# A change to a kernel

A Trainium2 kernel in raw Bass. Each change is traced through the code before it is run; then its result is given, and at the end why.

## The inputs

From the reference program:

~~~python
kernel_name = 'mk_hybrid_d2_jaxref_r8_d91d5f'
~~~

The reference program's inputs, by name, type and shape:

~~~text
L0_attn_a_x: float32 [32, 256, 128]
L0_attn_a_Wq: float32 [128, 128]
L0_attn_a_bq: float32 [128]
L0_attn_a_Wk: float32 [128, 128]
L0_attn_a_bk: float32 [128]
L0_attn_a_Wv: float32 [128, 128]
L0_attn_a_bv: float32 [128]
L0_attn_a_rel_emb: float32 [16, 511]
L0_attn_b_qkv_w: float32 [384, 128]
L0_attn_b_qkv_b: float32 [384]
L0_attn_b_out_w: float32 [128, 128]
L0_attn_b_out_b: float32 [128]
L0_ffn_Wg: float32 [8, 128]
L0_ffn_ln_scale: float32 [8, 128]
L0_ffn_ln_bias: float32 [8, 128]
L0_ffn_W1: float32 [8, 128, 32]
L0_ffn_b1: float32 [8, 32]
L0_ffn_W2: float32 [8, 32, 128]
L0_ffn_b2: float32 [8, 128]
L1_attn_a_Wq: float32 [128, 128]
L1_attn_a_bq: float32 [128]
L1_attn_a_Wk: float32 [128, 128]
L1_attn_a_bk: float32 [128]
L1_attn_a_Wv: float32 [128, 128]
L1_attn_a_bv: float32 [128]
L1_attn_a_Wo: float32 [128, 128]
L1_attn_a_bo: float32 [128]
L1_attn_a_rel_emb: float32 [257, 8]
L1_attn_b_w_qkv: float32 [3072, 128]
L1_attn_b_w_out: float32 [128, 1024]
L1_ffn_w_shared_in: float32 [128, 256]
L1_ffn_w_shared_out: float32 [128, 128]
L1_ffn_w1_shared: float32 [128, 256]
L1_ffn_w2: float32 [8, 128, 128]
L1_ffn_w_gate: float32 [128, 8]
L1_ffn_gate_bias: float32 [8]
~~~

## The kernel

This version passes the check below. Parts that the changes do not touch are left out, as marked.

~~~python
import numpy as np
import concourse.bass as bass
from concourse import mybir
from contextlib import ExitStack
F32 = mybir.dt.float32
BF16 = mybir.dt.bfloat16
ALU = mybir.AluOpType
ACT = mybir.ActivationFunctionType
AX = mybir.AxisListType
P = 128
D = 128
SEQ = 256
TPB = SEQ // P
NH = 16
DH = D // NH
PAD = 8
VW = 32
GH = P // VW
NG = NH // GH
NTERM = 6
# ... lines 21 to 24 left out
def chain(engine, sem, base):
    done = [0]
    def step(instruction):
        done[0] += 1
        instruction.then_inc(sem, 1)
    def settle(but=0):
        engine.wait_ge(sem, base + (done[0] - but))
    return step, settle, lambda: done[0]
def core(nc, ctx, n_batches):
    tiles = TPB * n_batches
    sb = lambda name, shape: ctx.enter_context(nc.sbuf_tensor(name, shape, F32))
    return {
# ... lines 37 to 42 left out
        "ident": sb("ident", [P, P]),
        "psum": ctx.enter_context(nc.psum_tensor("banks", [P, 8, 512], F32)),
    }
def load_steps(c, ctx, x_dram, ident_dram):
# ... lines 47 to 49 left out
    sem = nc.alloc_semaphore
    x_loaded = [sem(f"x_loaded{k}") for k in range(n_chunks)]
    ident_loaded, zeroed, stats_done, moments_done = sem("ident_loaded"), sem("zeroed"), sem("l_stats"), sem("l_mom")
    stats = ctx.enter_context(nc.sbuf_tensor("l_stats_sb", [P, 8, 6], F32))
    def issue(sp):
# ... lines 55 to 57 left out
        sp.dma_start(c["ident"][:, :], ident_dram).then_inc(ident_loaded, 16)
# ... lines 59 to 86 left out
def rstd_steps(c, tag, double):
    nc = c["nc"]
    chain_sem, root_in, root_out = (nc.alloc_semaphore(tag + n) for n in ("r_chain", "r_in", "r_out"))
# ... lines 90 to 94 left out
    def take_rstd(dve):
        step, settle, steps = chain(dve, chain_sem, 0)
# ... lines 97 to 121 left out
def store_stage(c, out_dram):
    nc = c["nc"]
    with nc.cleanup_on_exit(), ExitStack() as ctx:
        stored = nc.alloc_semaphore("stored")
# ... lines 126 to 134 left out
def later(n, by=1):
    return not isinstance(n, int) or n >= by
def each_pair(engine, count, unit):
    for u in range(2):
        unit(u, u)
    with engine.Fori(1, count // 2) as pair:
        for u in range(2):
            unit(pair * 2 + u, u)
def normalise(engine, c, xh, n, scale, tiles=TPB):
    for t in range(tiles):
        tile = bass.ds(n * tiles + t, 1)
        ins = engine.tensor_scalar(xh[:, t, :], c["x"][:, tile, :].rearrange("p a d -> p (a d)"),
                                      c["moments"][:, tile, 0], scale[:, tile], ALU.subtract, ALU.mult)
    return ins
def normalise_by_pool(pool, nc, c, xh, n, scale, centred, tiles=TPB):
    here = bass.ds(n * tiles, tiles)
    wide = lambda t: t.rearrange("p (t o) -> p t o", o=1).broadcast_to([P, tiles, D])
    nc.gpsimd.tensor_tensor(xh[:, :, :], c["x"][:, here, :], wide(c["moments"][:, here, 0]), ALU.subtract).then_inc(centred, 1)
    pool.wait_ge(centred, n + 1)
    return nc.gpsimd.tensor_tensor(xh[:, :, :], xh[:, :, :], wide(scale[:, here]), ALU.mult)
MEASURE_STEPS = 2
def updater(c, ctx, tag, tiles=TPB):
    nc = c["nc"]
    sb = lambda name, shape: ctx.enter_context(nc.sbuf_tensor(tag + name, shape, F32))
# ... lines 159 to 162 left out
    def measure(dve, n, step, settle, part):
        if part == 0:
# ... lines 165 to 167 left out
        elif part == 1:
# ... lines 169 to 175 left out
            nc.vector.tensor_scalar(c["moments"][:, bass.ds(n * tiles, tiles), :], fresh_moments[:, :, :], 0.0, None,
                                    ALU.add).then_inc(measured, 1)
            dve.wait_ge(measured, n + 1)
    def close(dve, n, step, settle, delta):
        add(n, delta)
        dve.wait_ge(summed, n + 1)
        for part in range(3):
            measure(dve, n, step, settle, part)
    return fresh, summed, added, add, measure, close
def attention_bias_stage(c, w, x_dram, ident_dram):
# ... lines 186 to 207 stand in the diff
        att = sb("att", [P, TPB, D])
        fresh, summed, added, add, measure, close = updater(c, ctx, "a_")
# ... lines 210 to 223 stand in the diff
        @block.sync
        def _(sp):
            issue_loads(sp)
            for dst, src in ((wq, w["wq"]), (wk, w["wk"]), (wv, w["wv"]), (bv, w["bv"]), (bqk, w["bqk"])):
                sp.dma_start(dst[:, :], src).then_inc(weights, 16)
            for g in range(NG):
# ... lines 230 to 268 stand in the diff
            act.wait_ge(weights, 16 * 5)
            nc.scalar.mul(bqk[:, 0:1], bqk[:, 0:1], scale).then_inc(bq_ready, 1)
            def copy_xt(n, u):
                act.wait_ge(xt_ps, n + 1)
# ... lines 273 to 300 stand in the diff
                    act.wait_ge(f_ps, n)
                nc.scalar.activation(ot[:, g, :], ps_o[:, g % 2, (g // 2) * SEQ:(g // 2 + 1) * SEQ],
# ... lines 303 to 330 stand in the diff
            take_moments(dve)
            take_rstd(dve)
            def norm(n):
                if later(n):
                    dve.wait_ge(xt_ps, n)
                normalise(nc.vector, c, xh, n, c["rstd"]).then_inc(xh_done, 1)
            def copy_v(n, u):
                dve.wait_ge(v_ps, n + 1)
                if later(n, 2):
                    dve.wait_ge(av_done, NG * (n - 1))
                nc.vector.tensor_tensor(va[:, u, :, :, 0:DH],
                                        ps_v.rearrange("p (t h d) -> p t h d", t=TPB, h=NH),
                                        bvb, ALU.add).then_inc(v_sb, 1)
            bvb = bv[:, :].rearrange("p (o h d) -> p o h d", o=1, h=NH).broadcast_to([P, TPB, NH, DH])
            def maxima(n, s):
# ... lines 346 to 365 stand in the diff
                step(nc.vector.reciprocal(rec[:, :], outs[:, :, DH]))
                settle()
                nc.vector.tensor_tensor(att[:, :, :].rearrange("p t (h d) -> p (t h) d", d=DH), outs[:, :, 0:DH],
                                                rec[:, :].rearrange("p (a o) -> p a o", o=1).broadcast_to([P, TPB * NH, DH]), ALU.mult).then_inc(f_done, 1)
            def finish(n, step, settle):
                dve.wait_ge(f_done, n + 1)
                close(dve, n, step, settle, att[:, :, :])
            def batch(n, u):
# ... lines 374 to 381 stand in the diff
                        divide(n - 1, step, settle)
                    if s == 5 and later(n):
                        dve.wait_ge(f_done, n)
                        add(n - 1, att[:, :, :])
                    if s in (6, 7, 8) and later(n):
                        dve.wait_ge(summed, n)
                        measure(dve, n - 1, step, settle, s - 6)
                    if s == 12:
                        copy_v(n + 1, 1 - u)
            norm(0)
# ... lines 392 to 398 stand in the diff
                group = bias[:, g * GH:(g + 1) * GH]
                nc.vector.tensor_scalar(group, group, -1.0, None, ALU.mult).then_inc(bias_neg, 1)
            dve.wait_ge(bias_neg, NG)
            maxima(0, 0)
            maxima(0, 1)
            each_pair(dve, c["batches"], batch)
            last = c["batches"] - 1
            step, settle, steps = chain(dve, dve_chain, last * 3)
            divide(last, step, settle)
            finish(last, step, settle)
        @block.tensor
        def _(pe):
            def transpose_x(n):
                pe.wait_ge(xh_done, n + 1)
                if later(n):
                    pe.wait_ge(xt_sb, n)
                    pe.wait_ge(v_sb, n - 1 if later(n, 2) else n)
                if later(n, 3):
                    pe.wait_ge(f_done, n - 2)
                for t in range(TPB):
                    ins = nc.tensor.transpose(ps_xt[:, t * P:(t + 1) * P], xh[:, t, :], c["ident"][:, :])
                ins.then_inc(xt_ps, 1)
            def project_qk(n, u):
                pe.wait_ge(xt_sb, n + 1)
                if later(n):
                    pe.wait_ge(qk_sb, n)
                nc.tensor.matmul(ps_qk[:, 0:SEQ], wq[:, :], xt[:, u], start=True, stop=True)
                nc.tensor.matmul(ps_qk[:, SEQ:2 * SEQ], wk[:, :], xt[:, u], start=True, stop=True).then_inc(qk_ps, 1)
            def project_v(n, u):
                if later(n):
                    pe.wait_ge(v_sb, n)
                    pe.wait_ge(xt_sb, n + 2)
                if later(n, 2):
                    pe.wait_ge(f_done, n - 1)
                for t in range(TPB):
                    ins = nc.tensor.matmul(ps_v[:, t * P:(t + 1) * P], xt[:, u, t * P:(t + 1) * P], wv[:, :], start=True, stop=True)
                ins.then_inc(v_ps, 1)
# ... lines 436 to 442 stand in the diff
                    ins = nc.tensor.matmul(ps_s[:, s % 2, qt * SEQ:(qt + 1) * SEQ], stack[:, u, 0, s, qt * P:(qt + 1) * P],
# ... lines 444 to 460 stand in the diff
                    pe.wait_ge(o_done, n * NG + g - 1)
                for kt in range(TPB):
                    for j in range(GH):
                        ins = nc.tensor.matmul(ps_o[j * VW:(j + 1) * VW, g % 2, (g // 2) * SEQ:(g // 2 + 1) * SEQ],
                                               va[:, u, kt, g * GH + j, :], pt[:, g % 2, j, kt, :],
                                               start=kt == 0, stop=kt == TPB - 1, tile_position=(0, j * VW))
                ins.then_inc(av_done, 1)
            def transpose_out(n):
                pe.wait_ge(o_done, NG * (n + 1))
                pe.wait_ge(xt_sb, n + 3)
                pe.wait_ge(qk_sb, n + 3)
                pe.wait_ge(v_sb, n + 2)
                for t in range(TPB):
                    for g in range(NG):
                        ins = nc.tensor.transpose(ps_f[:, t, g * P:(g + 1) * P], ot[:, g, t * P:(t + 1) * P], c["ident"][:, :])
                ins.then_inc(f_ps, 1)
            def batch(n, u):
                for s in range(NH):
                    scores(n, u, s + 3) if s + 3 < NH else scores(n + 1, 1 - u, s + 3 - NH)
                    transpose_p(n, s)
                    if s == 1 and later(n):
                        values(n - 1, 1 - u, NG - 1)
                    if s == 3 and later(n):
                        transpose_out(n - 1)
                    if s == 5:
                        transpose_x(n + 2)
                    if s == 7:
                        project_qk(n + 2, u)
                    if s == 11:
                        project_v(n + 1, 1 - u)
                    if s in (5, 9, 13):
                        values(n, u, (s - 5) // 4)
            pe.wait_ge(ident_loaded, 16)
            transpose_x(0)
            pe.wait_ge(weights, 16 * 5)
            project_qk(0, 0)
# ... lines 497 to 503 stand in the diff
            last = c["batches"] - 1
            values(last, last % 2, NG - 1)
            transpose_out(last)
CH = 64
NC = NH * CH // P
NPIECE = 12
def causal_attention_stage(c, w):
    nc = c["nc"]
    scale = -1.0 / float(np.sqrt(CH))
    DEPTH = 4
    with nc.cleanup_on_exit(), ExitStack() as ctx:
        sb = lambda name, shape, dt=F32: ctx.enter_context(nc.sbuf_tensor("c_" + name, shape, dt))
        sem = lambda n: nc.alloc_semaphore("c_" + n)
# ... lines 517 to 522 left out
        sc, prob = sb("sc", [P, DEPTH, P + SEQ]), sb("prob", [P, DEPTH, P + SEQ])
        nmax = sb("nmax", [P, DEPTH, TPB])
        total, share = sb("total", [P, DEPTH, TPB]), sb("share", [P, DEPTH, TPB])
        pt = sb("pt", [P, 4, P + SEQ])
        ot = sb("ot", [P, NC, SEQ])
        fresh, summed, added, add, measure, close = updater(c, ctx, "c_")
        ps_s, ps_t, ps_o, ring = c["psum"][:, 0:2], c["psum"][:, 2:4], c["psum"][:, 4:6], c["psum"][:, 6:8]
# ... lines 530 to 532 left out
        weights, dve_chain = (sem(n) for n in ("weights", "dve_chain"))
        xh_done, xt_ps, xt_sb, piece_ps, act_pieces, dve_pieces = (
            sem(n) for n in ("xh_done", "xt_ps", "xt_sb", "piece_ps", "act_pieces", "dve_pieces"))
        passed, passed_pool, s_ready, m_done, e_done, inverted, n_done, t_done, ce_done, co_done, av_done, o_done, y_ps = (
            sem(n) for n in ("passed", "passed_pool", "s_ready", "m_done", "e_done", "inverted", "n_done", "t_done", "ce_done",
                             "co_done", "av_done", "o_done", "y_ps"))
# ... lines 539 to 549 left out
        def _(pool):
            def divide(n, s):
                at = s % DEPTH
                pool.wait_ge(inverted, n * NH + s + 1)
                pool.sem_inc(passed_pool, 1)
                for t, span in SPAN:
                    ins = nc.gpsimd.tensor_scalar(prob[:, at, span], prob[:, at, span], 0.0, share[:, at, t:t + 1],
                                                  ALU.add, ALU.mult)
                ins.then_inc(n_done, 1)
            def batch(n, u):
                for s in range(NH):
                    divide(n, s)
            each_pair(pool, c["batches"], batch)
        def copy_piece(copy, n, u, i):
            bank = piece_bank(i)
            if i < 8:
# ... lines 566 to 568 left out
                return nc.scalar.activation(q[:, u, two, :].rearrange("p c t -> p (c t)"), bank, ACT.Copy, scale=scale)
# ... lines 570 to 572 left out
        def _(act):
            take_roots(act)
            def copy_xt(n):
                act.wait_ge(xt_ps, n + 1)
                if later(n):
                    act.wait_ge(piece_ps, NPIECE * n)
                nc.scalar.activation(xt[:, :], ps_xt, ACT.Copy).then_inc(xt_sb, 1)
            def piece(n, u, i):
                act.wait_ge(piece_ps, NPIECE * n + i + 1)
                if i == 0 and later(n, 2):
                    act.wait_ge(s_ready, NC * (n - 1))
                if i == 8 and later(n, 2):
                    act.wait_ge(av_done, NC * (n - 1))
                copy_piece(lambda out, in_: nc.scalar.activation(out, in_, ACT.Copy), n, u, i).then_inc(act_pieces, 1)
            def exps(n, s):
                h, at = n * NH + s, s % DEPTH
                act.wait_ge(m_done, h + 1)
                if s >= DEPTH or later(n):
                    act.wait_ge(t_done, h + 1 - DEPTH)
                for t, span in SPAN:
                    ins = nc.scalar.activation(prob[:, at, span], sc[:, at, span], ACT.Exp, bias=nmax[:, at, t:t + 1],
                                               scale=-1.0, accum_out=total[:, at, t:t + 1])
                ins.then_inc(e_done, 1)
            def copy_pt(n, s):
                act.wait_ge(t_done, n * NH + s + 1)
                if s >= 4 or later(n):
                    act.wait_ge(av_done, n * NC + s // 2 - 1)
                nc.scalar.activation(pt[:, s % 4, :], ps_t[:, s % 2, 0:P + SEQ], ACT.Copy).then_inc(co_done, 1)
            def copy_out(n, pr):
                act.wait_ge(av_done, n * NC + pr + 1)
                if pr == 0 and later(n):
                    act.wait_ge(y_ps, n)
                nc.scalar.activation(ot[:, pr, :], ps_o[:, pr % 2, 0:SEQ], ACT.Copy).then_inc(o_done, 1)
# ... lines 606 to 610 left out
            def batch(n, u):
                for pr in range(NC):
                    if pr >= 1:
                        copy_out(n, pr - 1)
                    elif later(n):
                        copy_out(n - 1, NC - 1)
                    exps(n, 2 * pr + 2) if pr + 1 < NC else exps(n + 1, 0)
                    copy_pt(n, 2 * pr + 1)
                    if pr == 0:
                        copy_xt(n + 1)
                    exps(n, 2 * pr + 3) if pr + 1 < NC else exps(n + 1, 1)
                    for i in AT_PAIR[pr]:
                        if i % 2 == 0:
                            piece(n + 1, 1 - u, i)
# ... lines 625 to 627 left out
        def _(dve):
            take_rstd(dve)
            def norm(n):
                if later(n):
                    dve.wait_ge(xt_ps, n)
                normalise(nc.vector, c, xh, n, c["rstd"]).then_inc(xh_done, 1)
            def piece(n, u, i):
                dve.wait_ge(piece_ps, NPIECE * n + i + 1)
                if i == 1 and later(n, 2):
                    dve.wait_ge(s_ready, NC * (n - 1))
                if i == 9 and later(n, 2):
                    dve.wait_ge(av_done, NC * (n - 1))
                copy_piece(nc.vector.tensor_copy, n, u, i).then_inc(dve_pieces, 1)
            def maxima(n, s):
                h, at = n * NH + s, s % DEPTH
                dve.wait_ge(s_ready, n * NC + s // 2 + 1)
                if s >= DEPTH or later(n):
                    dve.wait_ge(e_done, h + 1 - DEPTH)
                dve.sem_inc(passed, 1)
# ... lines 647 to 651 left out
                ins.then_inc(m_done, 1)
            def invert(n, s):
                at = s % DEPTH
# ... lines 655 to 658 left out
            def copy_pt(n, s):
                dve.wait_ge(t_done, n * NH + s + 1)
                if s >= 4 or later(n):
                    dve.wait_ge(av_done, n * NC + s // 2 - 1)
                nc.vector.tensor_copy(pt[:, s % 4, :], ps_t[:, s % 2, 0:P + SEQ]).then_inc(ce_done, 1)
# ... lines 664 to 675 left out
            def batch(n, u):
                step, settle, steps = chain(dve, dve_chain, (n - 1) * 2)
                for pr in range(NC):
                    following = [(n, 2 * pr + 2), (n, 2 * pr + 3)] if pr + 1 < NC else [(n + 1, 0), (n + 1, 1)]
                    maxima(*following[0])
                    copy_pt(n, 2 * pr)
                    maxima(*following[1])
                    if pr == 1 and later(n):
                        add_result(n - 1)
                    invert(*following[0])
                    for i in AT_PAIR[pr]:
                        if i % 2:
                            piece(n + 1, 1 - u, i)
                    if pr in (2, 3, 4) and later(n):
                        dve.wait_ge(summed, n)
                        measure(dve, n - 1, step, settle, pr - 2)
                    if pr == 6:
                        norm(n + 2)
                    invert(*following[1])
            each_pair(dve, c["batches"], batch)
            last = c["batches"] - 1
            step, settle, steps = chain(dve, dve_chain, last * 2)
# ... lines 698 to 702 left out
        def _(pe):
# ... lines 704 to 708 left out
                    ins = nc.tensor.transpose(ps_xt[:, t * P:(t + 1) * P], xh[:, t, :], c["ident"][:, :])
                ins.then_inc(xt_ps, 1)
            def piece(n, i):
# ... lines 712 to 716 left out
                if i < 8:
                    for j in range(2):
                        at = (i // 2 * 2 + j) * P
# ... lines 720 to 742 left out
                    ins = nc.tensor.transpose(ps_t[:, s % 2, i * P:(i + 1) * P], prob[:, s % DEPTH, i * P:(i + 1) * P], c["ident"][:, :])
# ... lines 744 to 775 left out
            def batch(n, u):
                for pr in range(NC):
                    for j in range(2):
                        transpose_p(n, 2 * pr + j)
                    if pr == 0:
                        transpose_x(n + 1)
                    for i in AT_PAIR[pr]:
                        piece(n + 1, i)
                    if pr == 0 and later(n):
                        project_out(n - 1)
                    scores(n, u, pr + 2) if pr + 2 < NC else scores(n + 1, 1 - u, pr + 2 - NC)
                    values(n, u, pr)
# ... lines 788 to 790 left out
def gated_expert_stage(c, w, tag, out_dram=None):
# ... lines 792 to 795 left out
    with nc.cleanup_on_exit(), ExitStack() as ctx:
        sb = lambda name, shape, dt=F32: ctx.enter_context(nc.sbuf_tensor(tag + name, shape, dt))
        sem = lambda n: nc.alloc_semaphore(tag + n)
# ... lines 799 to 804 left out
        logit, prob, left, cand, pick1, pick2 = (sb(n, [P, BT, NE]) for n in ("logit", "prob", "left", "cand", "pick1", "pick2"))
        weight = sb("weight", [P, 2, BT, NE])
        peak, total = sb("peak", [P, BT]), sb("total", [P, BT])
        fresh, summed, added, add, measure, close = updater(c, ctx, tag, BT)
        ps_xt, ps_ab, ps_r, ps_so = c["psum"][:, 0], c["psum"][:, 1:3], c["psum"][:, 3:7], c["psum"][:, 7]
        ps_logit = ps_xt[:, 0:BT * NE].rearrange("p (t e) -> p t e", e=NE)
        weights, stored, rstd_done, centred, dve_chain, gate_chain = (
            sem(n) for n in ("weights", "stored", "rstd_done", "centred", "dve_chain", "gate_chain"))
        xh_done, xt_ps, xt_sb, logit_ps, logit_sb, exp_in, exp_out, ab_ps, gate_sb, hid_done, so_ps, r_ps, r_used, weighed = (
            sem(n) for n in ("xh_done", "xt_ps", "xt_sb", "logit_ps", "logit_sb", "exp_in", "exp_out", "ab_ps", "gate_sb",
                             "hid_done", "so_ps", "r_ps", "r_used", "weighed"))
# ... lines 816 to 838 left out
                    ins = nc.tensor.transpose(ps_xt[:, t * P:(t + 1) * P], xh[:, t, :], c["ident"][:, :])
# ... lines 840 to 922 left out
        def _(dve):
# ... lines 924 to 988 left out
            def unit(n, u):
                step, settle, steps = chain(dve, dve_chain, n * (4 * 7 + MEASURE_STEPS))
# ... lines 991 to 1003 left out
BT = 4
BTOK = BT * P
NE = 8
# ... lines 1007 to 1019 left out
def expert_stage(c, w, tag):
    nc = c["nc"]
    blocks = c["tiles"] // BT
    with nc.cleanup_on_exit(), ExitStack() as ctx:
        sb = lambda name, shape, dt=F32: ctx.enter_context(nc.sbuf_tensor(tag + name, shape, dt))
        sem = lambda n: nc.alloc_semaphore(tag + n)
# ... lines 1026 to 1037 left out
        fresh, summed, added, add, measure, close = updater(c, ctx, tag, BT)
# ... lines 1039 to 1042 left out
        weights, rstd_done, centred, fold_ps, ready, w_chain, dve_chain = (
            sem(n) for n in ("weights", "rstd_done", "centred", "fold_ps", "ready", "w_chain", "dve_chain"))
        xh_done, xt_ps, xt_sb, h_ps, logit_ps, h_sb, picked_done, pick_ps, pick_sb, mask_ps, masked_done, y_ps = (
            sem(n) for n in ("xh_done", "xt_ps", "xt_sb", "h_ps", "logit_ps", "h_sb", "picked_done", "pick_ps", "pick_sb",
                             "mask_ps", "masked_done", "y_ps"))
# ... lines 1048 to 1068 left out
                    ins = nc.tensor.transpose(ps_xt[:, t * P:(t + 1) * P], xh[:, t, :], c["ident"][:, :])
# ... lines 1070 to 1087 left out
                    ins = nc.tensor.transpose(ps_pick[0:NE, t * P:(t + 1) * P], picked[:, t, :], c["ident"][:, :])
# ... lines 1089 to 1155 left out
        def _(dve):
# ... lines 1157 to 1190 left out
            def unit(n, u):
                step, settle, steps = chain(dve, dve_chain, n * 6)
# ... lines 1193 to 1201 left out
            step, settle, steps = chain(dve, dve_chain, blocks * 6)
# ... lines 1203 to 1205 left out
def linear_attention_stage(c, w):
    nc = c["nc"]
    NS = 4
    KV = DH + 1
    with nc.cleanup_on_exit(), ExitStack() as ctx:
        sb = lambda name, shape, dt=F32: ctx.enter_context(nc.sbuf_tensor("b_" + name, shape, dt))
        sem = lambda n: nc.alloc_semaphore("b_" + n)
        wq, wk, wv, wo, bv, bk_row, bo = (sb(n, [P, D]) for n in ("wq", "wk", "wv", "wo", "bv", "bk_row", "bo"))
        bqk, own, causal = sb("bqk", [P, 2]), sb("own", [P, NH * VW]), sb("causal", [P, P])
# ... lines 1215 to 1226 left out
        fresh, summed, added, add, measure, close = updater(c, ctx, "b_")
# ... lines 1228 to 1230 left out
        ps_qk, ps_xt, ps_kv = c["psum"][:, 6], c["psum"][:, 7, 0:SEQ], c["psum"][:, 7, SEQ:SEQ + NH * KV]
        ps_bqk, ps_own = c["psum"][:, 0, 0:2], c["psum"][:, 1, 0:NH * KV]
        weights, preset, rstd_done, centred, dve_chain, measure_chain, passed, ordered, order_ps, placed = (
            sem(n) for n in ("weights", "preset", "rstd_done", "centred", "dve_chain", "measure_chain", "passed", "ordered",
                             "order_ps", "placed"))
        xh_done, xt_ps, xt_sb, qk_ps, v_ps, raw_done, qk_sb, v_sb, kn_sum, kn_done, kv_ps, kv_sb = (
            sem(n) for n in ("xh_done", "xt_ps", "xt_sb", "qk_ps", "v_ps", "raw_done", "qk_sb", "v_sb", "kn_sum", "kn_done",
                             "kv_ps", "kv_sb"))
        s_ready, m_done, av_done, o_done, f_ps, f_done, at_ps, at_sb, y_ps, y_used = (
            sem(n) for n in ("s_ready", "m_done", "av_done", "o_done", "f_ps", "f_done", "at_ps", "at_sb", "y_ps", "y_used"))
# ... lines 1241 to 1249 left out
        def _(pool):
# ... lines 1251 to 1272 left out
            def batch(n, u):
                norm(n + 2)
                features(n + 1, 1 - u)
            each_pair(pool, c["batches"], batch)
        @block.scalar
        def _(act):
# ... lines 1279 to 1301 left out
            def batch(n, u):
                relu_qk(n + 1)
                if later(n):
                    copy_att(n - 1)
                copy_out(n, 0)
                copy_xt(n + 2, u)
                copy_out(n, 1)
# ... lines 1309 to 1315 left out
        def _(dve):
# ... lines 1317 to 1353 left out
            def measure_all(n):
                step, settle, steps = chain(dve, measure_chain, n * MEASURE_STEPS)
# ... lines 1356 to 1365 left out
            def batch(n, u):
                mask(n, 0)
                if later(n):
                    divide(n - 1, *divide_chain(n - 1))
                mask(n, 1)
                natural(n + 1, 1 - u)
                mask(n, 2)
                state(n + 1, 1 - u)
                if later(n):
                    add_result(n - 1)
                mask(n, 3)
                if later(n):
                    measure_all(n - 1)
# ... lines 1379 to 1401 left out
        def _(pe):
# ... lines 1403 to 1408 left out
                    ins = nc.tensor.transpose(ps_xt[:, t * P:(t + 1) * P], xh[:, t, :], c["ident"][:, :])
# ... lines 1410 to 1429 left out
            def scores(n, u, k):
# ... lines 1431 to 1434 left out
                for i in range(2):
                    for t in range(TPB):
                        here = slice(t * P, (t + 1) * P)
                        for b in range(2):
                            quad, m = 2 * (k % 2) + b, 2 * (k // 2) + i
                            rows, at = slice(quad * VW, (quad + 1) * VW), (i * TPB + t) * P
# ... lines 1441 to 1468 left out
                        ins = nc.tensor.transpose(ps_f[:, t, g * P:(g + 1) * P], ot[:, g, t * P:(t + 1) * P], c["ident"][:, :])
# ... lines 1470 to 1473 left out
                    ins = nc.tensor.transpose(ps_at[:, t * P:(t + 1) * P], att[:, t, :], c["ident"][:, :])
# ... lines 1475 to 1480 left out
            def batch(n, u):
                if later(n):
                    transpose_out(n - 1)
                project_qk(n + 1, 1 - u)
                scores(n, u, 1)
                values(n, u, 0)
                if later(n):
                    transpose_att(n - 1)
                project_v(n + 1, 1 - u)
                scores(n, u, 2)
                values(n, u, 1)
                if later(n):
                    project_out(n - 1)
                state(n + 1, 1 - u)
                scores(n, u, 3)
                values(n, u, 2)
                transpose_x(n + 2)
                scores(n + 1, 1 - u, 0)
                values(n, u, 3)
# ... lines 1500 to 1519 left out
def attention_relative_stage(c, w):
    nc = c["nc"]
    scale = -1.0 / float(np.sqrt(DH))
    with nc.cleanup_on_exit(), ExitStack() as ctx:
        sb = lambda name, shape, dt=F32: ctx.enter_context(nc.sbuf_tensor("r_" + name, shape, dt))
        sem = lambda n: nc.alloc_semaphore("r_" + n)
        wq, wk, wv, wo, bv, bo = (sb(n, [P, D]) for n in ("wq", "wk", "wv", "wo", "bv", "bo"))
        bqk, own, part_of = sb("bqk", [P, 2]), sb("own", [P, NH]), sb("part_of", [P, 3])
        table = sb("table", [P, REL_W], BF16)
        xh, xt = sb("xh", [P, TPB, D]), sb("xt", [P, 2, SEQ])
        qt, kt = sb("qt", [P, SEQ]), sb("kt", [P, 2, SEQ])
        split_q = sb("split_q", [P, 2, SEQ])
        rest, parts = sb("rest", [P, 2, SEQ]), sb("parts", [P, 3, 2, SEQ], BF16)
        stack = sb("stack", [P, 2, NH, SEQ], BF16)
        spread = sb("spread", [P, 2, P, NH, TPB])
        va = sb("va", [P, 2, TPB, NH, VW])
        nmax = sb("nmax", [P, 2, 2])
        prob = sb("prob", [P, 2, 2, SEQ])
        pt = sb("pt", [P, TPB, NH * TPB, P])
        ot = sb("ot", [P, NG, SEQ])
        rec, att, att_t, delta = sb("rec", [P, TPB * NH]), sb("att", [P, TPB, D]), sb("att_t", [P, SEQ]), sb("delta", [P, TPB, D])
        fresh, summed, added, add, measure, close = updater(c, ctx, "r_")
        ps_s, ps_t, ps_o = c["psum"][:, 0:2], c["psum"][:, 2:4], c["psum"][:, 4:6]
        ps_qk, ps_xt, ps_v = c["psum"][:, 6], c["psum"][:, 7, 0:SEQ], c["psum"][:, 7, SEQ:2 * SEQ]
        ps_f, ps_at, ps_y = c["psum"][:, 6:8], c["psum"][:, 4, 0:SEQ], c["psum"][:, 4, SEQ:2 * SEQ]
        weights, preset, bq_ready, table_chain, table_done, pool_chain, dve_chain = (
            sem(n) for n in ("weights", "preset", "bq_ready", "table_chain", "table_done", "pool_chain", "dve_chain"))
        xh_done, xt_ps, xt_sb, qk_ps, v_ps, qk_sb, v_sb, parts_done, stacked, spread_done = (
            sem(n) for n in ("xh_done", "xt_ps", "xt_sb", "qk_ps", "v_ps", "qk_sb", "v_sb", "parts_done", "stacked", "spread_done"))
        s_ready, m_done, e_done, t_done, ce_done, co_done, av_done, o_done, f_ps, f_done, at_ps, at_sb, y_ps, y_used = (
            sem(n) for n in ("s_ready", "m_done", "e_done", "t_done", "ce_done", "co_done", "av_done", "o_done", "f_ps", "f_done",
                             "at_ps", "at_sb", "y_ps", "y_used"))
        n_weights = 16 * 10
        STACK = 16 * 2 * NTERM
# ... lines 1554 to 1588 left out
            def split(n, u):
                pool.wait_ge(qk_sb, n + 1)
                if later(n):
                    pool.wait_ge(stacked, STACK * n)
                if later(n, 2):
                    pool.wait_ge(s_ready, STEPS * (n - 1))
                step, settle, steps = chain(pool, pool_chain, n * 1)
                hi, mid, lo = (parts[:, k] for k in range(3))
                nc.gpsimd.tensor_tensor(rest[:, :, :], split_q[:, :, :], hi, ALU.subtract)
                step(nc.gpsimd.tensor_tensor(mid, split_q[:, :, :], hi, ALU.subtract))
                settle()
                nc.gpsimd.tensor_tensor(lo, rest[:, :, :], mid, ALU.subtract).then_inc(parts_done, 1)
                nc.gpsimd.tensor_tensor(spread[:, u], qt[:, :].rearrange("p (t q o) -> p q o t", t=TPB, o=1).broadcast_to([P, P, NH, TPB]),
                                        own[:, :].rearrange("p (o h t) -> p o h t", o=1, t=1).broadcast_to([P, P, NH, TPB]),
                                        ALU.mult).then_inc(spread_done, 1)
# ... lines 1604 to 1616 left out
            def copy_qk(n, u):
                act.wait_ge(qk_ps, n + 1)
                if later(n):
                    act.wait_ge(spread_done, n)
                    act.wait_ge(stacked, STACK * n)
                if later(n, 2):
                    act.wait_ge(s_ready, STEPS * (n - 1))
                nc.scalar.activation(kt[:, u, :], ps_qk[:, SEQ:2 * SEQ], ACT.Identity, bias=bqk[:, 1:2])
                nc.scalar.activation(qt[:, :], ps_qk[:, 0:SEQ], ACT.Identity, bias=bqk[:, 0:1], scale=scale)
# ... lines 1626 to 1632 left out
            def exps(n, s):
                h = n * STEPS + s
                act.wait_ge(m_done, h + 1)
                if s >= 2 or later(n):
                    act.wait_ge(t_done, h - 1)
                for i in range(2):
                    ins = nc.scalar.activation(prob[:, s % 2, i, :], ps_s[:, s % 2, i * SEQ:(i + 1) * SEQ], ACT.Exp,
                                               bias=nmax[:, s % 2, i:i + 1], scale=-1.0)
                ins.then_inc(e_done, 1)
            def copy_pt(n, s):
                act.wait_ge(t_done, n * STEPS + s + 1)
                if s == 1 and later(n):
                    act.wait_ge(av_done, n * NG)
                nc.scalar.activation(to_pt(s), from_ps(s), ACT.Copy).then_inc(co_done, 1)
# ... lines 1647 to 1714 left out
            def copy_pt(n, s):
                dve.wait_ge(t_done, n * STEPS + s + 1)
                if s == 0 and later(n):
                    dve.wait_ge(av_done, n * NG)
                nc.vector.tensor_copy(to_pt(s), from_ps(s)).then_inc(ce_done, 1)
# ... lines 1720 to 1733 left out
            def batch(n, u):
                step, settle, steps = chain(dve, dve_chain, (n - 1) * 3)
                for s in range(STEPS):
                    maxima(n, s + 1) if s + 1 < STEPS else maxima(n + 1, 0)
                    if s % 2:
                        copy_pt(n, s - 1)
                    if s == 3 and later(n):
                        divide(n - 1, step, settle)
                    if s == 5:
                        norm(n + 2)
                    if s == 7 and later(n):
                        add_result(n - 1)
                    if s in (8, 9, 10) and later(n):
                        dve.wait_ge(summed, n)
                        measure(dve, n - 1, step, settle, s - 8)
                    if s == 12:
                        copy_v(n + 1, 1 - u)
# ... lines 1751 to 1788 left out
                    ins = nc.tensor.transpose(ps_xt[:, t * P:(t + 1) * P], xh[:, t, :], c["ident"][:, :])
# ... lines 1790 to 1858 left out
                        ins = nc.tensor.transpose(ps_f[:, t, g * P:(g + 1) * P], ot[:, g, t * P:(t + 1) * P], c["ident"][:, :])
# ... lines 1860 to 1863 left out
                    ins = nc.tensor.transpose(ps_at[:, t * P:(t + 1) * P], att[:, t, :], c["ident"][:, :])
# ... lines 1865 to 1870 left out
            def batch(n, u):
                for s in range(STEPS):
                    scores(n, u, s + 2) if s + 2 < STEPS else scores(n + 1, 1 - u, s + 2 - STEPS)
                    if s == 0 and later(n):
                        for g in range(NG):
                            values(n - 1, 1 - u, g)
                    transpose_p(n, s)
                    if s == 2 and later(n):
                        transpose_out(n - 1)
                    if s == 4 and later(n):
                        transpose_att(n - 1)
                    if s == 6 and later(n):
                        project_out(n - 1)
                    if s == 9:
                        transpose_x(n + 2)
                    if s == 11:
                        project_qk(n + 2, u)
                        project_v(n + 1, 1 - u)
# ... lines 1889 to 1997 left out
~~~

## The check

Each version is built for the chip and then run in the instruction-level simulator with its race detector on. The run must end, and the outputs must be finite and agree with the reference within bounds. A version can fail by a data race, a semaphore race, a deadlock, NaN or inf, wrong values, a read of memory that it has not written, or a refusal by the build. The simulator fills memory that was never written with NaN and refuses most reads of bytes that still belong to an earlier tile.

## Change 1, to the kernel above

~~~diff
--- before.py
+++ after.py
@@ -186,22 +186,22 @@
     nc = c["nc"]
     scale = -1.0 / float(np.sqrt(DH))
     DEPTH = 4
+    BY_ACT = (5, 13)
     with nc.cleanup_on_exit(), ExitStack() as ctx:
         sb = lambda name, shape, dt=F32: ctx.enter_context(nc.sbuf_tensor("a_" + name, shape, dt))
         sem = lambda n: nc.alloc_semaphore("a_" + n)
         wq, wk, wv, bv = (sb(n, [P, D]) for n in ("wq", "wk", "wv", "bv"))
-        bqk, zero = sb("bqk", [P, 2]), sb("zero", [P, 2])
+        bqk = sb("bqk", [P, 2])
         bias = sb("bias", [P, NH, TPB, SEQ])
         xh = sb("xh", [P, TPB, D])
         xt = sb("xt", [P, 2, SEQ])
         qk = sb("qk", [P, 2, SEQ])
         rest = sb("rest", [P, 2, SEQ])
-        parts = sb("parts", [P, 3, 2, SEQ], BF16)
+        parts = sb("parts", [P, 2, 3, 2, SEQ], BF16)
         stack = sb("stack", [P, 2, 2, NH, SEQ], BF16)
         va = sb("va", [P, 2, TPB, NH, VW])
         sc = sb("sc", [P, DEPTH, TPB, SEQ])
         nmax = sb("nmax", [P, DEPTH, TPB])
-        prob = sb("prob", [P, DEPTH, TPB, SEQ])
         pt = sb("pt", [P, 2, GH, TPB, SEQ])
         ot = sb("ot", [P, NG, SEQ])
         rec = sb("rec", [P, TPB * NH])
@@ -210,14 +210,17 @@
         ps_s, ps_t, ps_o = c["psum"][:, 0:2], c["psum"][:, 2:4], c["psum"][:, 4:6]
         ps_qk, ps_xt, ps_v = c["psum"][:, 6], c["psum"][:, 7, 0:SEQ], c["psum"][:, 7, SEQ:2 * SEQ]
         ps_f = c["psum"][:, 6:8]
-        passed = sem("passed")
+        passed, passed_pool = sem("passed"), sem("passed_pool")
         weights, bias_in, preset, cleared, bias_neg, bq_ready = (
             sem(n) for n in ("weights", "bias_in", "preset", "cleared", "bias_neg", "bq_ready"))
-        xh_done, xt_ps, xt_sb, qk_ps, v_ps, qk_sb, v_sb, parts_done, stacked, pool_chain = (
-            sem(n) for n in ("xh_done", "xt_ps", "xt_sb", "qk_ps", "v_ps", "qk_sb", "v_sb", "parts_done", "stacked", "pool_chain"))
-        s_ready, m_done, e_done, t_done, ce_done, co_done, av_done, o_done, f_ps, f_done, dve_chain = (
-            sem(n) for n in ("s_ready", "m_done", "e_done", "t_done", "ce_done", "co_done", "av_done", "o_done", "f_ps", "f_done", "dve_chain"))
+        xh_done, xt_ps, xt_sb, qk_ps, v_ps, qk_sb, v_sb, rest_done, mid_done, parts_done, less_act = (
+            sem(n) for n in ("xh_done", "xt_ps", "xt_sb", "qk_ps", "v_ps", "qk_sb", "v_sb", "rest_done", "mid_done", "parts_done", "less_act"))
+        s_ready, m_done, less_done, t_done, e_done, av_done, o_done, f_ps, f_done, dve_chain = (
+            sem(n) for n in ("s_ready", "m_done", "less_done", "t_done", "e_done", "av_done", "o_done", "f_ps", "f_done", "dve_chain"))
         STACK = 16 * 2 * NTERM
+        stacked = [sem("stacked0"), sem("stacked1")]
+        def stack_count(n, u):
+            return (n - u) * (STACK // 2) + STACK
         issue_loads, take_moments, ident_loaded = load_steps(c, ctx, x_dram, ident_dram)
         take_roots, take_rstd = rstd_steps(c, "a_", double=False)
         block = ctx.enter_context(nc.Block())
@@ -230,39 +233,53 @@
                 sp.dma_start(bias[:, g * GH:(g + 1) * GH], w["bias"][:, g * GH:(g + 1) * GH]).then_inc(bias_in, 16)
             def stack_up(n, u):
                 sp.wait_ge(parts_done, n + 1)
+                if later(n, 2):
+                    sp.wait_ge(s_ready, NH * (n - 1))
                 for t in range(NTERM):
                     for side, part in ((0, Q_PART[t]), (1, K_PART[t])):
-                        sp.dma_start(stack[t * DH:(t + 1) * DH, u, side], parts[:, part, side, :]).then_inc(stacked, 16)
+                        sp.dma_start(stack[t * DH:(t + 1) * DH, u, side], parts[:, u, part, side, :]).then_inc(stacked[u], 16)
             sp.wait_ge(cleared, 1)
             stack_up(0, 0)
-            sp.wait_ge(preset, 4)
+            sp.wait_ge(preset, 3)
             stack_up(1, 1)
             each_pair(sp, c["batches"], lambda n, u: stack_up(n + 2, u))
-            sp.wait_ge(stacked, STACK * (c["batches"] + 2))
+            for u in range(2):
+                sp.wait_ge(stacked[u], stack_count(c["batches"] + u, u))
         @block.gpsimd
         def _(pool):
             nc.gpsimd.memset(va[:, :, :, :, :], 0.0).then_inc(preset, 1)
-            nc.gpsimd.memset(zero[:, :], 0.0).then_inc(preset, 1)
             nc.gpsimd.memset(stack[:, 1], 0.0).then_inc(preset, 1)
-            pool.wait_ge(preset, 3)
+            pool.wait_ge(preset, 2)
             nc.gpsimd.memset(va[:, :, :, :, DH:DH + 1], 1.0).then_inc(preset, 1)
-            def split(n):
-                pool.wait_ge(qk_sb, n + 1)
-                if later(n):
-                    pool.wait_ge(stacked, STACK * n)
-                step, settle, steps = chain(pool, pool_chain, n * 2)
-                hi, mid, lo = (parts[:, k] for k in range(3))
-                step(nc.gpsimd.tensor_tensor(hi, qk[:, :, :], zero[:, :].rearrange("p (a o) -> p a o", o=1).broadcast_to([P, 2, SEQ]), ALU.add))
-                settle()
-                nc.gpsimd.tensor_tensor(rest[:, :, :], qk[:, :, :], hi, ALU.subtract)
-                step(nc.gpsimd.tensor_tensor(mid, qk[:, :, :], hi, ALU.subtract))
-                settle()
-                if later(n, 2):
-                    pool.wait_ge(s_ready, NH * (n - 1))
-                nc.gpsimd.tensor_tensor(lo, rest[:, :, :], mid, ALU.subtract).then_inc(parts_done, 1)
-            split(0)
-            split(1)
-            each_pair(pool, c["batches"], lambda n, u: split(n + 2))
+            def split(n, u, part):
+                hi, mid, lo = (parts[:, u, k] for k in range(3))
+                if part == 0:
+                    pool.wait_ge(qk_sb, n + 1)
+                    nc.gpsimd.tensor_tensor(rest[:, :, :], qk[:, :, :], hi, ALU.subtract).then_inc(rest_done, 1)
+                elif part == 1:
+                    nc.gpsimd.tensor_tensor(mid, qk[:, :, :], hi, ALU.subtract).then_inc(mid_done, 1)
+                else:
+                    pool.wait_ge(rest_done, n + 1)
+                    pool.wait_ge(mid_done, n + 1)
+                    nc.gpsimd.tensor_tensor(lo, rest[:, :, :], mid, ALU.subtract).then_inc(parts_done, 1)
+            def less_max(n, s):
+                at = s % DEPTH
+                pool.wait_ge(m_done, n * NH + s + 1)
+                pool.sem_inc(passed_pool, 1)
+                for qt in range(TPB):
+                    ins = nc.gpsimd.tensor_scalar(sc[:, at, qt, :], sc[:, at, qt, :], -1.0, nmax[:, at, qt:qt + 1],
+                                                  ALU.mult, ALU.add)
+                ins.then_inc(less_done, 1)
+            def batch(n, u):
+                for s in range(NH):
+                    if s not in BY_ACT:
+                        less_max(n, s)
+                    if s in (10, 11, 12):
+                        split(n + 2, u, s - 10)
+            for n in range(2):
+                for k in range(3):
+                    split(n, n, k)
+            each_pair(pool, c["batches"], batch)
         @block.scalar
         def _(act):
             take_roots(act)
@@ -273,28 +290,30 @@
                 if later(n, 2):
                     act.wait_ge(v_ps, n - 1)
                 nc.scalar.activation(xt[:, u], ps_xt, ACT.Copy).then_inc(xt_sb, 1)
-            def copy_qk(n):
+            def copy_qk(n, u):
                 act.wait_ge(qk_ps, n + 1)
                 if later(n):
                     act.wait_ge(parts_done, n)
+                if later(n, 2):
+                    act.wait_ge(stacked[u], stack_count(n - 2, u))
+                nc.scalar.activation(parts[:, u, 0, 0, :], ps_qk[:, 0:SEQ], ACT.Identity, bias=bqk[:, 0:1], scale=scale)
+                nc.scalar.activation(parts[:, u, 0, 1, :], ps_qk[:, SEQ:2 * SEQ], ACT.Identity, bias=bqk[:, 1:2])
                 nc.scalar.activation(qk[:, 0, :], ps_qk[:, 0:SEQ], ACT.Identity, bias=bqk[:, 0:1], scale=scale)
                 nc.scalar.activation(qk[:, 1, :], ps_qk[:, SEQ:2 * SEQ], ACT.Identity, bias=bqk[:, 1:2]).then_inc(qk_sb, 1)
+            def less_max(n, s):
+                at = s % DEPTH
+                act.wait_ge(m_done, n * NH + s + 1)
+                for qt in range(TPB):
+                    ins = nc.scalar.activation(sc[:, at, qt, :], sc[:, at, qt, :], ACT.Identity, bias=nmax[:, at, qt:qt + 1],
+                                               scale=-1.0)
+                ins.then_inc(less_act, 1)
             def exps(n, s):
-                h, at = n * NH + s, s % DEPTH
-                act.wait_ge(m_done, h + 1)
-                if s >= DEPTH or later(n):
-                    act.wait_ge(t_done, h + 1 - DEPTH)
-                for qt in range(TPB):
-                    ins = nc.scalar.activation(prob[:, at, qt, :], sc[:, at, qt, :], ACT.Exp,
-                                               bias=nmax[:, at, qt:qt + 1], scale=-1.0)
-                ins.then_inc(e_done, 1)
-            def copy_pt(n, s):
-                act.wait_ge(t_done, n * NH + s + 1)
-                g, j = s // GH, s % GH
-                if j == 1 and (g > 1 or later(n)):
+                h, g = n * NH + s, s // GH
+                act.wait_ge(t_done, h + 1)
+                if s % GH == 0 and (g > 1 or later(n)):
                     act.wait_ge(av_done, n * NG + g - 1)
-                nc.scalar.activation(pt[:, g % 2, j], ps_t[:, s % 2].rearrange("p (k q) -> p k q", k=TPB),
-                                     ACT.Copy).then_inc(co_done, 1)
+                nc.scalar.activation(pt[:, g % 2, s % GH], ps_t[:, s % 2].rearrange("p (k q) -> p k q", k=TPB), ACT.Exp,
+                                     scale=1.0).then_inc(e_done, 1)
             def copy_out(n, g):
                 act.wait_ge(av_done, n * NG + g + 1)
                 if g == 0 and later(n):
@@ -303,28 +322,23 @@
                                      ACT.Copy).then_inc(o_done, 1)
             def batch(n, u):
                 for s in range(NH):
-                    exps(n, s + 1) if s + 1 < NH else exps(n + 1, 0)
-                    if s == 0 and later(n):
-                        copy_pt(n - 1, NH - 1)
-                    if s == 0 and not later(n):
-                        copy_qk(1)
+                    if s + 1 in BY_ACT:
+                        less_max(n, s + 1)
+                    exps(n, s)
                     if s == 2 and later(n):
                         copy_out(n - 1, NG - 1)
                     if s == 6:
                         copy_xt(n + 2, u)
                     if s == 9:
-                        copy_qk(n + 2)
-                    if s % 2 == 0 and s:
-                        copy_pt(n, s - 1)
+                        copy_qk(n + 2, u)
                     if s in (6, 10, 14):
                         copy_out(n, (s - 6) // 4)
             copy_xt(0, 0)
             act.wait_ge(bq_ready, 1)
-            copy_qk(0)
+            copy_qk(0, 0)
             copy_xt(1, 1)
-            exps(0, 0)
+            copy_qk(1, 1)
             each_pair(act, c["batches"], batch)
-            copy_pt(c["batches"] - 1, NH - 1)
             copy_out(c["batches"] - 1, NG - 1)
         @block.vector
         def _(dve):
@@ -346,20 +360,13 @@
                 h, at = n * NH + s, s % DEPTH
                 dve.wait_ge(s_ready, h + 1)
                 if s >= DEPTH or later(n):
-                    dve.wait_ge(e_done, h + 1 - DEPTH)
+                    dve.wait_ge(t_done, h + 1 - DEPTH)
                 dve.sem_inc(passed, 1)
                 for qt in range(TPB):
                     ins = nc.vector.tensor_tensor_reduce(
                         out=sc[:, at, qt, :], in0=ps_s[:, s % 2, qt * SEQ:(qt + 1) * SEQ], in1=bias[:, s, qt, :],
                         scale=1.0, scalar=BIG, op0=ALU.add, op1=ALU.min, accum_out=nmax[:, at, qt:qt + 1])
                 ins.then_inc(m_done, 1)
-            def copy_pt(n, s):
-                dve.wait_ge(t_done, n * NH + s + 1)
-                g, j = s // GH, s % GH
-                if j == 0 and (g > 1 or later(n)):
-                    dve.wait_ge(av_done, n * NG + g - 1)
-                nc.vector.tensor_copy(pt[:, g % 2, j], ps_t[:, s % 2].rearrange("p (k q) -> p k q", k=TPB)
-                                      ).then_inc(ce_done, 1)
             def divide(n, step, settle):
                 outs = ps_f.rearrange("p t (h v) -> p (t h) v", v=VW)
                 dve.wait_ge(f_ps, n + 1)
@@ -374,8 +381,6 @@
                 step, settle, steps = chain(dve, dve_chain, (n - 1) * 3)
                 for s in range(NH):
                     maxima(n, s + 2) if s + 2 < NH else maxima(n + 1, s + 2 - NH)
-                    if s % 2:
-                        copy_pt(n, s - 1)
                     if s == 2:
                         norm(n + 2)
                     if s == 4 and later(n):
@@ -392,7 +397,7 @@
             nc.vector.memset(stack[:, 0], 0.0).then_inc(cleared, 1)
             norm(1)
             dve.wait_ge(weights, 16 * 5)
-            dve.wait_ge(preset, 4)
+            dve.wait_ge(preset, 3)
             copy_v(0, 0)
             dve.wait_ge(bias_in, 16 * NG)
             for g in range(NG):
@@ -436,7 +441,7 @@
             def scores(n, u, s):
                 h = n * NH + s
                 if s == 0:
-                    pe.wait_ge(stacked, STACK * (n + 1))
+                    pe.wait_ge(stacked[u], stack_count(n, u))
                 if s >= 2 or later(n):
                     pe.wait_ge(m_done, h - 1)
                 for qt in range(TPB):
@@ -444,17 +449,19 @@
                                            stack[:, u, 1, s, :], start=True, stop=True)
                 ins.then_inc(s_ready, 1)
             def transpose_p(n, s):
-                pe.wait_ge(e_done, n * NH + s + 1)
+                if s in BY_ACT:
+                    pe.wait_ge(less_act, n * len(BY_ACT) + BY_ACT.index(s) + 1)
+                else:
+                    pe.wait_ge(less_done, n * (NH - len(BY_ACT)) + sum(x not in BY_ACT for x in range(s + 1)))
                 if s >= 2 or later(n):
-                    pe.wait_ge(co_done if s % 2 else ce_done, n * (NH // 2) + s // 2)
+                    pe.wait_ge(e_done, n * NH + s - 1)
                 for qt in range(TPB):
                     for kt in range(TPB):
                         ins = nc.tensor.transpose(ps_t[:, s % 2, kt * SEQ + qt * P:kt * SEQ + (qt + 1) * P],
-                                                  prob[:, s % DEPTH, qt, kt * P:(kt + 1) * P], c["ident"][:, :])
+                                                  sc[:, s % DEPTH, qt, kt * P:(kt + 1) * P], c["ident"][:, :])
                 ins.then_inc(t_done, 1)
             def values(n, u, g):
-                pe.wait_ge(ce_done, n * (NH // 2) + 2 * (g + 1))
-                pe.wait_ge(co_done, n * (NH // 2) + 2 * (g + 1))
+                pe.wait_ge(e_done, n * NH + (g + 1) * GH)
                 if g == 0:
                     pe.wait_ge(v_sb, n + 1)
                 if g >= 2:
@@ -497,7 +504,7 @@
             project_v(0, 0)
             transpose_x(1)
             project_qk(1, 1)
-            pe.wait_ge(preset, 4)
+            pe.wait_ge(preset, 3)
             for s in range(3):
                 scores(0, 0, s)
             each_pair(pe, c["batches"], batch)
~~~

### Trace

1. Hunks in order.
- Declarations: `BY_ACT = (5, 13)` is new; `zero` and `prob` go; `parts` gains a slot axis of 2.
- Semaphores: `passed_pool`, `rest_done`, `mid_done`, `less_act`, `less_done` and a two-entry `stacked` come; `pool_chain`, `ce_done`, `co_done` go.
- SP: `stack_up` reads `parts[:, u, ...]` and waits `s_ready`; `preset` falls from 4 to 3.
- Pool: `split` is in three parts, and `less_max` works on `sc` in place.
- ACT: `copy_qk` writes the bf16 high part; `exps` reads `ps_t` and writes `pt`.
- DVE: `maxima` waits `t_done`; its `copy_pt` goes.
- PE: `transpose_p` reads `sc`; `values` and `scores` get new waits.

2. Space and operands. `prob` took 4*2*256*4 = 8192 bytes per partition and `parts` grows by 3072, so the sum shrinks. Semaphores printed for the stage go from 28 to 31. Pool touches only `sc`, `nmax`, `qk`, `parts` and `rest`, all SBUF. `ps_t` is read by ACT, which may read PSUM. The pool `tensor_scalar` with an immediate and a `[P,1]` operand has the form that `divide` in the causal stage has. Exp with no bias operand uses a default zero; nothing printed refuses it.

3. Is `preset` still right? Increments: memset of `va`, memset of `stack[:, 1]`, then `pool.wait_ge(preset, 2)`, then the ones column. The total is 3. SP, DVE and PE all wait for 3. `zero` has no remaining printed reader. Closed.

4. Arithmetic. Before: exp(-sc + nmax), then transpose. Now: `ALU.mult` by -1.0, `ALU.add` of `nmax`, transpose, then Exp with scale 1.0. ACT's variant gives Identity(-1.0*sc + nmax). Both equal the old argument, and exp commutes with a transpose. The high part is bf16 of the same `scale*x+bias` that fills `qk`, so `rest = qk - hi` and `mid` keep their meaning. The values match, provided that the bias is finite; its contents are not printed.

5. Does any access to an `sc` slot overlap? Head h uses slot h%4. `maxima(h)` waits `t_done >= h+1-4`, so transpose h-4 is complete. That transpose waited `less_done` or `less_act`, which also covers the `nmax` reads. At n=0, s=4: `t_done >= 1`, right. Inside one head: `m_done` n*16+s+1, then less_max, then PE.

6. PE counts. With s=4, n=0, `less_done` must be 5: heads 0..4, right. s=5: `less_act >= 1`. s=6: the sum over 0..6 without 5 is 6; the pool has done 0..4 and 6. s=13: `less_act >= 2`. s=15: 14. For n=1, s=0: 14+1 = 15, right. Each semaphore has one incrementing engine, so no wait can be met by a foreign increment.

7. `ps_t` banks. transpose s writes bank 2+s%2 after `e_done >= n*16+s-1`, that is exps(s-2). At s=0, n=1: `e_done >= 15`, which is head 14 of batch 0, same bank. ACT meanwhile reads the other bank. No collision.

8. `pt` slots. exps at s%4==0 waits `av_done >= n*4+g-1`. g=2, n=0: 1, values(0,0). n=1, g=0: 3, values(0,2), the last user of slot 0. g=1: 4, values(0,3). The three other heads of a group follow on ACT's FIFO. `values` waits `e_done >= n*16+4(g+1)`, covering all four.

9. `parts` and `qk`. copy_qk(2,0) waits `parts_done >= 2`, so lo of batch 1 is complete; that followed `rest_done` and `mid_done`, hence all `qk` reads. It also waits `stacked[0] >= stack_count(0,0) = 192`, all 12 DMAs of stack_up(0). copy_qk(3,1): (1-1)*96+192 = 192 on `stacked[1]`. copy_qk(4,0): 2*96+192 = 384, right. Pool's writes to mid and lo follow `qk_sb`, so they inherit that wait. `rest` is rewritten only after `qk_sb` n+1, which ACT gives after `parts_done` n.

10. Can a DMA count be filled by the next batch? The Trainium skill's DMA page warns that two transfers in flight on one semaphore can satisfy a wait early. stack_up(2,0) waits `s_ready >= 16`, so scores(0) ran, and these began after `stacked[0] >= 192`. stack_up(3,1) likewise follows scores(1). Increments on one semaphore therefore never straddle a wait. The final SP wait for u=0 is B*96+192 = 192*(B/2+1), matching stack_ups 0,2,...,B; u=1 has 1,3,...,B+1, the same number.

11. `stack` slot reuse: stack_up(n+2,u) waits `s_ready >= 16(n+1)`, so every matmul reading slot u is done. The wait moved from the pool to SP and has the same count. Initial zeroing is still guarded by `cleared` and `preset`.

12. Does start-up lock? PE: transpose_x(0), project_qk(0), project_v(0), transpose_x(1), project_qk(1). ACT: copy_xt(0), copy_qk(0), copy_xt(1), copy_qk(1) needing `parts_done >= 1`. Pool gives that from split(0) after `qk_sb` 1. PE's project_qk(1) needs `qk_sb` 1 and `xt_sb` 2. No cycle.

13. Steady batch, tight places. ACT s=4: less_max(5) needs maxima(5), which DVE reaches at s=3 and which needs scores(5) (PE s=2) and `t_done` of head 1. PE s=4 needs exps(2), already issued. ACT s=12: less_max(13) needs scores(13) at PE s=10 and `t_done` of head 9, both earlier. ACT s=9: copy_qk(n+2) needs project_qk at PE s=7, which needs copy_xt(n+2) at ACT s=6, which needs transpose_x at PE s=5. Pool s=10 less_max(10), then part 0, needs `qk_sb` n+3 from ACT s=9; exps(9) needs pool head 9, issued before. Part 1 and part 2 need only pool's own work. Closed.

14. Batch boundary. PE s=1: values(n-1,3) needs `e_done` 16n; ACT issues exps(n-1,15) before exps(n,0). ACT s=2 copy_out(n-1,3) needs it, then PE s=3 transpose_out needs `o_done` 4n, and `qk_sb` n+2, given in batch n-1 at s=9. divide follows at DVE s=4. ACT's copy_out(n,0) at s=6 needs values(n,0) at PE s=5, needing `e_done` for heads 0..3. Sound.

15. Last batch. PE issues scores(B,0..2), DVE maxima(B,0..1); neither needs a less_max of batch B. `stacked` for B comes from stack_up(B). ACT's former trailing `copy_pt` has no counterpart, since exps(n,15) lies inside the batch. Tail values(last, 3) needs `e_done` 16B, given.

16. Weighing. No fault was found. The riskiest new access is the in-place rewrite of `sc` shared among DVE, Pool, ACT and PE; it is closed by `dve.wait_ge(t_done, h + 1 - DEPTH)` behind the two waits in `transpose_p`. Remaining doubt lies in left-out lines such as the inside of `add`. The forecast is a pass.

Verdict before the run: it passes the check (chance of passing: 86 in 100).

### Result

The version passed the check. It also gave the right result on a Trainium2 chip.

## Why change 1 passed

A near version failed with a semaphore race:

~~~text
SemaphoreRace: PE (I-1852) waits for semaphore $121 a_stacked >= 192, which can be met by SP (I-72) (incremented it to 16), SP (I-73) (incremented it to 32), SP (I-74) (incremented it to 48), SP (I-75) (incremented it to 64), SP (I-76) (incremented it to 80), SP (I-77) (incremented it to 96), SP (I-78) (incremented it to 112), SP (I-79) (incremented it to 128), SP (I-80) (incremented it to 144), SP (I-81) (incremented it to 160), SP (I-82) (incremented it to 176), SP (I-83) (incremented it to 192) and also by SP (I-76) (incremented it to 80), SP (I-77) (incremented it to 96), SP (I-78) (incremented it to 112), SP (I-79) (incremented it to 128), SP (I-80) (incremented it to 144), SP (I-81) (i [cut]
~~~

From that version to this one (the hunks that bear on the fault; one other is left out):

~~~diff
--- before.py
+++ after.py
@@ -214,9 +214,12 @@
         weights, bias_in, preset, cleared, bias_neg, bq_ready = (
             sem(n) for n in ("weights", "bias_in", "preset", "cleared", "bias_neg", "bq_ready"))
-        xh_done, xt_ps, xt_sb, qk_ps, v_ps, qk_sb, v_sb, rest_done, mid_done, parts_done, stacked, less_act = (
-            sem(n) for n in ("xh_done", "xt_ps", "xt_sb", "qk_ps", "v_ps", "qk_sb", "v_sb", "rest_done", "mid_done", "parts_done", "stacked", "less_act"))
+        xh_done, xt_ps, xt_sb, qk_ps, v_ps, qk_sb, v_sb, rest_done, mid_done, parts_done, less_act = (
+            sem(n) for n in ("xh_done", "xt_ps", "xt_sb", "qk_ps", "v_ps", "qk_sb", "v_sb", "rest_done", "mid_done", "parts_done", "less_act"))
         s_ready, m_done, less_done, t_done, e_done, av_done, o_done, f_ps, f_done, dve_chain = (
             sem(n) for n in ("s_ready", "m_done", "less_done", "t_done", "e_done", "av_done", "o_done", "f_ps", "f_done", "dve_chain"))
         STACK = 16 * 2 * NTERM
+        stacked = [sem("stacked0"), sem("stacked1")]
+        def stack_count(n, u):
+            return (n - u) * (STACK // 2) + STACK
         issue_loads, take_moments, ident_loaded = load_steps(c, ctx, x_dram, ident_dram)
         take_roots, take_rstd = rstd_steps(c, "a_", double=False)
@@ -235,5 +238,5 @@
                 for t in range(NTERM):
                     for side, part in ((0, Q_PART[t]), (1, K_PART[t])):
-                        sp.dma_start(stack[t * DH:(t + 1) * DH, u, side], parts[:, u, part, side, :]).then_inc(stacked, 16)
+                        sp.dma_start(stack[t * DH:(t + 1) * DH, u, side], parts[:, u, part, side, :]).then_inc(stacked[u], 16)
             sp.wait_ge(cleared, 1)
             stack_up(0, 0)
@@ -292,5 +296,5 @@
                     act.wait_ge(parts_done, n)
                 if later(n, 2):
-                    act.wait_ge(stacked, STACK * (n - 1))
+                    act.wait_ge(stacked[u], stack_count(n - 2, u))
                 nc.scalar.activation(parts[:, u, 0, 0, :], ps_qk[:, 0:SEQ], ACT.Identity, bias=bqk[:, 0:1], scale=scale)
                 nc.scalar.activation(parts[:, u, 0, 1, :], ps_qk[:, SEQ:2 * SEQ], ACT.Identity, bias=bqk[:, 1:2])
@@ -438,5 +442,5 @@
                 h = n * NH + s
                 if s == 0:
-                    pe.wait_ge(stacked, STACK * (n + 1))
+                    pe.wait_ge(stacked[u], stack_count(n, u))
                 if s >= 2 or later(n):
                     pe.wait_ge(m_done, h - 1)
~~~

The easiest place to break was the count of the stacking DMAs. In the kernel before the change, the pool ran `pool.wait_ge(stacked, STACK * n)` inside `split(n)`, for n from 1, before it wrote `parts`. `stack_up(n)` waits for `parts_done` n+1, so its DMAs started only after those of n-1 had landed, and one `stacked` was safe.

The change doubles `parts` and drops that wait. In the near version `stack_up(0, 0)` and `stack_up(1, 1)` can be in flight together on one semaphore. Each issues 12 DMAs of 16, so 192. PE's `pe.wait_ge(stacked, STACK * (n + 1))` for batch 0 waits for 192. The message lists I-72 to I-83 as one way to reach it, and a second way that begins at I-76; the rest is cut, but the second set very likely draws on DMAs of `stack_up(1, 1)`. The DMA page of the Trainium skill gives the rule: two DMAs in flight that share a semaphore can pass a wait before the earlier one has landed, so each in-flight slot needs its own.

Here `.then_inc(stacked[u], 16)` and `stack_count` supply that. Within one slot, `stack_up(2, 0)` waits for `s_ready` 16. Those scores follow `stacked[0]` at 192, so the next round on that semaphore starts only after the previous count is complete. `copy_qk(2, 0)` also waits for `stacked[0]` 192 before it rewrites slot 0 of `parts`.

The trace in hindsight. The forecast was right. Step 10 decided it: it asked whether the next batch could fill a DMA count and closed that with `s_ready` 16 behind `stacked[0]` 192. Step 9 closed the reuse of `parts`. Recounted: 12 DMAs give 192, `stack_count(2, 0)` is 384, the semaphores are 31, and `less_done` is 15 at batch 1, head 0. No step that bears on the verdict is false. Step 2 says that Pool touches only `sc`, `nmax`, `qk`, `parts` and `rest`, which leaves out its memsets of `va` and `stack`; both are SBUF, so its conclusion stands. Step 2 guessed that Exp with no bias operand is accepted, and step 4 assumed a finite bias; the simulator pass and the right result on the chip settle both for this run. The doubt about the left-out inside of `add` rested on unseen lines.

To carry over. When a change double-buffers the source of DMAs and drops the wait that kept successive rounds apart, check whether two rounds can now be in flight on one semaphore. If each slot has its own, check that its next round starts only after the full count has been waited for.
